# A change to a kernel

A Trainium2 kernel in raw Bass. Each change is traced through the code before it is run; then its result is given, and at the end why.

## The inputs

From the reference program:

~~~python
kernel_name = 'mk_adaln_attn_ffn_d1_seqx_r2_7b9f08'
~~~

The reference program's inputs, by name, type and shape:

~~~text
x: float32 [64, 128, 512]
cond_1024: float32 [64, 512]
L0_cond_W_z: float32 [512, 512]
L0_cond_U_z: float32 [512, 512]
L0_cond_C_z: float32 [512, 512]
L0_cond_b_z: float32 [512]
L0_cond_W_r: float32 [512, 512]
L0_cond_U_r: float32 [512, 512]
L0_cond_C_r: float32 [512, 512]
L0_cond_b_r: float32 [512]
L0_cond_W: float32 [512, 512]
L0_cond_U: float32 [512, 512]
L0_cond_C: float32 [512, 512]
L0_cond_b: float32 [512]
L0_attn_W: float32 [512, 512]
L0_attn_bias: float32 [512]
L0_cond2_weight: float32 [512, 512]
L0_ffn_W_r: float32 [512, 512]
L0_ffn_W_k: float32 [512, 512]
L0_ffn_W_v: float32 [512, 512]
L0_ffn_mu_r: float32 [512]
L0_ffn_mu_k: float32 [512]
~~~

## The kernel

This version passes the check below. Parts that the changes do not touch are left out, as marked.

~~~python
from contextlib import ExitStack
import numpy as np
import concourse.bass as bass
from concourse import mybir
F32 = mybir.dt.float32
F32R = mybir.dt.float32r
F16 = mybir.dt.float16
U32 = mybir.dt.uint32
ALU = mybir.AluOpType
ACT = mybir.ActivationFunctionType
AX_X = mybir.AxisListType.X
RMAX = bass.bass_isa.ReduceOp.max
P = 128
B, T, D = 64, 128, 512
KT = D // P
STEPS = 4
WINDOWS = T // STEPS
N = STEPS * B
HALF = KT // 2
STATE_SCALE = 2.0 ** 14
WEIGHT_TOP = 2.0 ** 14
TINY = 2.0 ** -90
EXPONENT = 0x7F800000
PASSES = ((0, 0), (0, 1), (1, 0))
EPS = 1e-08
YS_SCALE = float(np.float32(1.0) / np.sqrt(np.float32(D)))
# ... lines 27 to 34 stand in the diff
def gru_ffn_kernel(nc, x, weights, small, bias_row, out):
    ctx = ExitStack()
    with ctx:
        def sb(name, shape, dt=F32):
            return ctx.enter_context(nc.sbuf_tensor(name, shape, dt))
        def sem(name):
            return ctx.enter_context(nc.semaphore(name))
        def psum(name, shape):
            return ctx.enter_context(nc.psum_tensor(name, shape, F32))
# ... lines 44 to 49 stand in the diff
        rh_parts = sb("rh_parts", [P, 2, KT, B], F16)
        YW = (STEPS + 1) * B
        scratch = sb("scratch", [P, 5 * KT * N + KT * YW])
        bufs = scratch[:, 0:5 * KT * N].rearrange("p (i k n) -> p i k n", i=5, k=KT)
        rproj, zproj, hproj, x2, raw = (bufs[:, i] for i in range(5))
# ... lines 55 to 61 stand in the diff
        bias_in, bias_sum = work[0:1, 0:D], work[0:1, D:2 * D]
        cond_v = {n: sb("v_" + n, [P, KT, B]) for n in WC}
        ys = sb("ys", [P, KT, B])
        demod = sb("demod", [P, KT, B])
        vec = sb("vec", [P, NVEC, KT])
        rest = sb("rest", [P, NVEC, KT])
        attn_bias = sb("attn_bias", [P, KT])
        wmax = sb("wmax", [P, len(W16)])
        wtop = sb("wtop", [P, len(W16)])
        wpow = sb("wpow", [P, len(W16)])
        wrec = sb("wrec", [P, len(W16)])
        wscale = sb("wscale", [P, len(W16)])
        unscale = sb("unscale", [P, len(W16)])
        zero = sb("zero", [P, 1])
        one = sb("one", [P, 1])
        ps_r, ps_z, ps_c = (psum("ps_" + n, [P, 2, KT, B])[:, 0] for n in "rzc")
# ... lines 78 to 84 stand in the diff
        ysq_done, root_done = sem("ysq_done"), sem("root_done")
        max_done, top_done, pow_done, scale_done = sem("max_done"), sem("top_done"), sem("pow_done"), sem("scale_done")
        w_hi, w_lo = sem("w_hi"), sem("w_lo")
        cleared = sem("cleared")
        r_acc, z_acc, c_acc = sem("r_acc"), sem("z_acc"), sem("c_acc")
        acc = {n: sem(n + "_acc") for n in PRODUCTS}
        taken = {n: sem(n + "_taken") for n in PRODUCTS}
        r_pre, z_pre, c_pre = sem("r_pre"), sem("z_pre"), sem("c_pre")
        r_sig, z_sig, c_tanh = sem("r_sig"), sem("z_sig"), sem("c_tanh")
        rh_full, rh_hi, rh_ready = sem("rh_full"), sem("rh_hi"), sem("rh_ready")
        diff_done, zdiff_done, state_done = sem("diff_done"), sem("zdiff_done"), sem("state_done")
        h_hi, h_ready = sem("h_hi"), sem("h_ready")
        x_hi, x_ready = sem("x_hi"), sem("x_ready")
        x2_done, xs_done, xs_hi, xs_ready = sem("x2_done"), sem("xs_done"), sem("xs_hi"), sem("xs_ready")
        prev_k_tile, mix_k, xk_hi, xk_ready = sem("prev_k_tile"), sem("mix_k"), sem("xk_hi"), sem("xk_ready")
        prev_r_tile, mix_r, xr_hi, xr_ready = sem("prev_r_tile"), sem("mix_r"), sem("xr_hi"), sem("xr_ready")
        y_kept = sem("y_kept")
        relu_sq, kact_hi, kact_ready = sem("relu_sq"), sem("kact_hi"), sem("kact_ready")
        out_ready = sem("out_ready")
        raw_in = [sem(f"raw_in{h}") for h in range(2)]
        res_in = [sem(f"res_in{h}") for h in range(2)]
        out_stored = [sem(f"out_stored{h}") for h in range(2)]
        def wait(eng, semaphore, value):
            if not isinstance(value, int) or value > 0:
                eng.wait_ge(semaphore, value)
        def halves(g, h):
            return 2 * g + h + 1
        def half(buf, h):
            return buf[:, HALF * h:HALF * h + HALF]
        def over_time(a):
            k = a.shape[1]
            return a.unsqueeze(2).broadcast_to([P, k, STEPS, B])
        def by_time(a):
# ... lines 118 to 149 stand in the diff
            def window(g, gru=True, tail=True, proj=True):
                if proj:
                    if tail:
                        sp.wait_ge(kact_ready, halves(g - 1, 1))
                    else:
                        sp.wait_ge(x_ready, halves(g, 1))
                    load_raw(g + 1)
                if tail:
                    for h in range(2):
                        sp.wait_ge(out_ready, halves(g - 1, h))
                        sp.dma_start(out[g - 1][:, HALF * h:HALF * h + HALF], half(x2, h)).then_inc(out_stored[h], 16)
                if gru:
                    for h in range(2):
# ... lines 163 to 171 stand in the diff
            window(WINDOWS - 1, proj=False)
            window(WINDOWS, gru=False, proj=False)
            for h in range(2):
                sp.wait_ge(out_stored[h], 16 * WINDOWS)
        @block.tensor
        def _(pe):
            def tile_product(ps_tile, w, data, m, ks, first, last, **group):
                for k in ks:
                    for i, (wp, dp) in enumerate(PASSES):
                        mm = pe.matmul(ps_tile, w[:, wp, k, m * P:(m + 1) * P], data(dp, k),
# ... lines 182 to 184 left out
            def step_product(ps, w, data, done):
                for m in range(KT):
                    mm = tile_product(ps[:, m], wt[w], data, m, range(KT), True, True)
                mm.then_inc(done, 1)
            def reset_update(g, s):
                wait(pe, h_ready, STEPS * g + s)
                step_product(ps_r, "u_r", lambda dp, k: hist[:, dp, k, (s - 1) % STEPS], r_acc)
                step_product(ps_z, "u_z", lambda dp, k: hist[:, dp, k, (s - 1) % STEPS], z_acc)
            def candidate(g, s):
                pe.wait_ge(rh_ready, STEPS * g + s + 1)
                step_product(ps_c, "u_h", lambda dp, k: rh_parts[:, dp, k], c_acc)
            def by_rows(name, ps, w, data, m):
                mm = tile_product(ps[m // HALF][:, m % HALF], wt[w], data, m, range(KT), True, True)
                if m % HALF == HALF - 1:
                    mm.then_inc(acc[name], 1)
            def by_cols(name, ps, w, data, k):
                for m in range(KT):
                    mm = tile_product(ps[m // HALF][:, m % HALF], wt[w], data, m, [k],
                                      k == 0 and m % HALF == 0, k == KT - 1, skip_group_check=True)
                    if k == KT - 1 and m % HALF == HALF - 1:
                        mm.then_inc(acc[name], 1)
            def parts(buf):
                return lambda dp, k: buf[:, dp, k]
# ... lines 208 to 216 left out
            def hidden_proj(g, ms):
                for m in ms:
                    if m % HALF == 0:
                        wait(pe, taken["zproj"], halves(g, m // HALF))
                    by_rows("hproj", ps_odd, "w_h", parts(x_parts), m)
            def cond(g, ms):
                for m in ms:
                    if m == 0:
                        pe.wait_ge(xs_ready, halves(g - 1, 1))
                    if m % HALF == 0:
                        pe.wait_ge(taken["attn"], halves(g - 1, m // HALF))
                    by_rows("cond", ps_even, "cond", parts(a_parts), m)
            def key(g, ks, gru=True):
                for k in ks:
                    if k == 0:
                        if gru:
                            pe.wait_ge(taken["hproj"], halves(g, 1))
                        else:
                            pe.wait_ge(taken["value"], halves(g - 2, 1))
# ... lines 236 to 248 stand in the diff
                        pe.wait_ge(taken["key"], halves(g - 1, 1))
                    if k % HALF == 0:
                        pe.wait_ge(kact_ready, halves(g - 1, k // HALF))
                    by_cols("value", ps_odd, "value", parts(a_parts), k)
            def reset_proj(g, ms, tail=True):
                for m in ms:
                    if m == 0:
                        pe.wait_ge(x_ready, halves(g + 1, 1))
                    if m % HALF == 0 and tail:
                        pe.wait_ge(taken["gate"], halves(g - 1, m // HALF))
                    if m % HALF == 0 and not tail:
                        wait(pe, taken["rproj"], halves(g, m // HALF))
                    by_rows("rproj", ps_even, "w_r", parts(x_parts), m)
            def update_proj(g, ms, tail=True):
                for m in ms:
                    if m % HALF == 0 and tail:
                        pe.wait_ge(taken["value"], halves(g - 1, m // HALF))
                    if m % HALF == 0 and not tail:
                        wait(pe, taken["hproj"], halves(g, m // HALF))
                    by_rows("zproj", ps_odd, "w_z", parts(x_parts), m)
            def window(g, gru=True, tail=True, proj=True):
# ... lines 270 to 296 left out
                    value(g, range(1, 4))
                if gru:
                    reset_update(g, 3)
                if proj:
                    reset_proj(g, every, tail)
                if gru:
# ... lines 303 to 310 stand in the diff
                        mm = pe.matmul(ps[:, m], w[:, k, m * P:(m + 1) * P], ys[:, k], start=k == 0, stop=k == KT - 1)
                mm.then_inc(cgate_acc, 1)
# ... lines 313 to 339 stand in the diff
            window(WINDOWS, gru=False, proj=False)
        @block.scalar
        def _(act):
            def sigmoid(buf, pre, done, n):
                act.wait_ge(pre, n)
                act.activation(buf, buf, ACT.Sigmoid).then_inc(done, 1)
            def gates(g, s):
                n = STEPS * g + s + 1
                sigmoid(rg, r_pre, r_sig, n)
                sigmoid(zg, z_pre, z_sig, n)
            def tanh(g, s):
                n = STEPS * g + s + 1
                act.wait_ge(c_pre, n)
                act.activation(hc, hc, ACT.Tanh).then_inc(c_tanh, 1)
            def take_attn(q, h):
# ... lines 355 to 357 left out
                for m in range(HALF):
                    a = act.activation(y_now[:, HALF * h + m], ps_even[h][:, m], ACT.Identity,
                                       bias=attn_bias[:, HALF * h + m:HALF * h + m + 1],
                                       scale=unscale[:, W16.index("attn"):W16.index("attn") + 1])
                a.then_inc(taken["attn"], 1)
            def split_hi(dst, src, ready, done, q, h):
                act.wait_ge(ready, halves(q, h))
                act.copy(half(dst[:, 0], h), half(src, h)).then_inc(done, 1)
            def prev(q, h, mu, done, last_reader):
                wait(act, last_reader, halves(q, h))
                if last_reader is x_ready:
                    act.wait_ge(taken["cond"], halves(q, h))
                for m in range(HALF * h, HALF * h + HALF):
                    act.mul(raw[:, m], y_shift[:, m], rest[:, mu, m:m + 1]).then_inc(done, 1)
# ... lines 372 to 378 left out
            def take_gate(q, h):
                act.wait_ge(y_kept, q + 1)
                act.wait_ge(acc["gate"], halves(q, h))
                act.activation(half(y_now, h), ps_even[h][:, :, :], ACT.Sigmoid).then_inc(taken["gate"], 1)
            def split_x(g, h, tail=True):
                act.wait_ge(raw_in[h], 16 * (g + 1))
                if tail:
                    act.wait_ge(acc["gate"], halves(g - 2, 1))
                elif g > 0:
                    act.wait_ge(acc["hproj"], halves(g - 1, 1))
                act.copy(half(x_parts[:, 0], h), half(raw, h)).then_inc(x_hi, 1)
            def window(g, gru=True, tail=True, proj=True):
                q = g - 1
                if gru:
                    gates(g, 0)
                if tail:
                    take_attn(q, 0)
                    take_attn(q, 1)
                    split_hi(a_parts, y_now, xs_done, xs_hi, q, 0)
                    split_hi(a_parts, y_now, xs_done, xs_hi, q, 1)
# ... lines 399 to 414 stand in the diff
                if tail:
                    relu(q, 0)
                    relu(q, 1)
                    split_hi(a_parts, raw, relu_sq, kact_hi, q, 0)
                    split_hi(a_parts, raw, relu_sq, kact_hi, q, 1)
# ... lines 420 to 424 left out
                if gru:
                    tanh(g, 2)
                if proj:
                    split_x(g + 1, 0, tail)
                    split_x(g + 1, 1, tail)
# ... lines 430 to 465 stand in the diff
                pool.tensor_tensor(half(raw, h), half(raw, h), half(raw, h), ALU.mult).then_inc(relu_sq, 1)
            def residual(q, h):
                pool.wait_ge(taken["value"], halves(q, h))
                pool.tensor_tensor(half(x2, h), half(x2, h), half(y_now, h), ALU.add).then_inc(out_ready, 1)
            def window(g):
                for stage_of in (square, residual):
                    for h in range(2):
                        stage_of(g - 1, h)
            with pool.Fori(1, WINDOWS + 1) as g:
                window(g)
        @block.vector
        def _(dve):
            def add_projection(dst, ps, w, name, proj, g, s, acc_sem, done):
                if s == 0:
                    dve.wait_ge(taken[name], halves(g, 1))
# ... lines 481 to 495 stand in the diff
                n = STEPS * g + s + 1
                add_projection(hc, ps_c, "u_h", "hproj", hproj, g, s, c_acc, c_pre)
                dve.wait_ge(c_tanh, n)
                dve.scalar_tensor_tensor(hc, hc, STATE_SCALE, state, ALU.mult, ALU.subtract).then_inc(diff_done, 1)
                dve.wait_ge(diff_done, n)
                dve.wait_ge(z_sig, n)
                dve.tensor_tensor(hc, hc, zg, ALU.mult).then_inc(zdiff_done, 1)
                dve.wait_ge(zdiff_done, n)
                dve.tensor_tensor(state, state, hc, ALU.add).then_inc(state_done, 1)
                dve.wait_ge(state_done, n)
                dve.tensor_copy(hist[:, 0, :, s], state).then_inc(h_hi, 1)
                dve.wait_ge(h_hi, n)
                dve.tensor_tensor(hist[:, 1, :, s], state, hist[:, 0, :, s], ALU.subtract).then_inc(h_ready, 1)
# ... lines 509 to 512 left out
            def take_rproj(g, h):
                take_proj("rproj", g, h, rproj, ps_even, "c_r")
            def take_zproj(g, h):
                take_proj("zproj", g, h, zproj, ps_odd, "c_z")
            def take_hproj(g, h):
                take_proj("hproj", g, h, hproj, ps_odd, "c_h")
            def split_lo(dst, src, hi, done, q, h):
                dve.wait_ge(hi, halves(q, h))
                dve.tensor_tensor(half(dst[:, 1], h), half(src, h), half(dst[:, 0], h).bitcast(F32), ALU.subtract)\
                    .then_inc(done, 1)
# ... lines 523 to 529 left out
            def take_cond(q, h):
                dve.wait_ge(acc["cond"], halves(q, h))
                dve.tensor_tensor(by_time(half(y_now, h)), by_time(ps_even[h]), over_time(half(demod, h)), ALU.mult)\
                    .then_inc(taken["cond"], 1)
            def mix(q, h, mu, prev_tile, done):
                dve.wait_ge(taken["cond"], halves(q, h))
                for m in range(HALF * h, HALF * h + HALF):
                    dve.wait_ge(prev_tile, KT * q + m + 1)
                    d = dve.scalar_tensor_tensor(raw[:, m], y_now[:, m], vec[:, mu, m:m + 1], raw[:, m],
                                                 ALU.mult, ALU.add)
                d.then_inc(done, 1)
            def take_value(q, h):
                dve.wait_ge(acc["value"], halves(q, h))
                dve.wait_ge(taken["gate"], halves(q, h))
                dve.tensor_tensor(half(y_now, h), half(y_now, h), ps_odd[h][:, :, :], ALU.mult)\
                    .then_inc(taken["value"], 1)
            def window(g, gru=True, tail=True, proj=True):
# ... lines 547 to 550 left out
                if tail:
                    style(q, 0)
                    style(q, 1)
                    split_lo(a_parts, y_now, xs_hi, xs_ready, q, 0)
                    split_lo(a_parts, y_now, xs_hi, xs_ready, q, 1)
                if gru:
                    take_hproj(g, 0)
# ... lines 558 to 575 stand in the diff
                    for h in range(2):
                        split_lo(a_parts, raw, kact_hi, kact_ready, q, h)
                if gru:
                    reset(g, 2)
                    update(g, 2)
# ... lines 581 to 590 left out
                if proj:
                    take_rproj(g + 1, 0)
                    take_rproj(g + 1, 1)
                if gru:
                    new_state(g, 3)
# ... lines 596 to 675 stand in the diff
            window(WINDOWS, gru=False, proj=False)
def kernel(**inputs):
    import concourse.bacc as bacc
    from concourse.bass_utils import run_bass_kernel_spmd as run
    f32 = {n: np.ascontiguousarray(a) for n, a in inputs.items()}
# ... lines 681 to 692 left out
    sources = {
        "c_r": ("L0_cond_C_r",), "c_z": ("L0_cond_C_z",), "c_h": ("L0_cond_C",),
        "u_r": ("L0_cond_U_r",), "u_z": ("L0_cond_U_z",), "u_h": ("L0_cond_U",),
        "w_r": ("L0_cond_W_r",), "w_z": ("L0_cond_W_z",), "w_h": ("L0_cond_W",),
        "cond": ("L0_cond2_weight",), "attn": ("L0_attn_W", True),
        "key": ("L0_ffn_W_k", True), "gate": ("L0_ffn_W_r", True), "value": ("L0_ffn_W_v", True),
    }
# ... lines 700 to 705 stand in the diff
    r = run(nc, [arrays], core_ids=[0])
    y = np.asarray(r.results[0]["out"]).reshape(WINDOWS, P, KT, STEPS, B)
    return np.ascontiguousarray(y.transpose(4, 0, 3, 2, 1)).reshape(B, T, D)
~~~

## The check

Each version is built for the chip and then run in the instruction-level simulator with its race detector on. The run must end, and the outputs must be finite and agree with the reference within bounds. A version can fail by a data race, a semaphore race, a deadlock, NaN or inf, wrong values, a read of memory that it has not written, or a refusal by the build. The simulator fills memory that was never written with NaN and refuses most reads of bytes that still belong to an earlier tile.

## Change 1, to the kernel above

~~~diff
--- before.py
+++ after.py
@@ -27,8 +27,11 @@
 W16 = ["attn", "u_r", "u_z", "u_h"]
 W32 = ["cond", "key", "gate", "value", "w_r", "w_z", "w_h"]
 WC = ["c_r", "c_z", "c_h"]
-STAGED = WC + ["attn", "cond", "cond_sq", "u_r", "u_z", "u_h", "key", "gate", "value", "w_r", "w_z", "w_h"]
-SLOTS = 3
+SLOT_OF = {"w_r": 0, "w_z": 1, "u_r": 2, "c_r": 3, "c_z": 0, "u_z": 1, "u_h": 2, "w_h": 3, "c_h": 1,
+           "attn": 2, "cond": 3, "cond_sq": 4, "key": 2, "gate": 3, "value": 2}
+SPLIT_ORDER = ["w_r", "w_z", "u_r", "u_z", "u_h", "w_h", "attn", "cond", "key", "gate", "value"]
+FIRST = 6
+MAX_ORDER = [n for n in SPLIT_ORDER if n in W16]
 B_R, B_Z, B_H, MU_R, MU_K = range(5)
 NVEC = 5
 PRODUCTS = ["attn", "hproj", "cond", "key", "gate", "value", "rproj", "zproj"]
@@ -44,6 +47,8 @@
         wt = {n: sb("w_" + n, [P, 2, KT, D], F32R) for n in W32}
         wt |= {n: sb("w_" + n, [P, 2, KT, D], F16) for n in W16}
         x_parts = sb("x_parts", [P, 2, KT, N], F32R)
+        with nc.sbuf_tensor("stage_ab", [P, 2, KT, D], F32) as stage_ab:
+            pass
         a_parts = sb("a_parts", [P, 2, KT, N], F32R)
         b_parts = sb("b_parts", [P, 2, KT, N], F32R)
         hist = sb("hist", [P, 2, KT, STEPS, B], F16)
@@ -55,7 +60,12 @@
         yy = scratch[:, 5 * KT * N:5 * KT * N + KT * YW].rearrange("p (k n) -> p k n", k=KT)
         y_now = yy[:, :, B:YW]
         y_shift = yy[:, :, 0:N]
-        stage = scratch[:, 0:SLOTS * KT * D].rearrange("p (i k m) -> p i k m", i=SLOTS, k=KT)
+        def rows(first):
+            return scratch[:, first * KT * N:first * KT * N + KT * D].rearrange("p (k m) -> p k m", k=KT)
+        slots = [rows(0), rows(2), stage_ab[:, 0], stage_ab[:, 1], rows(3)]
+        ysq, dvar, droot, dinv, dtmp = (
+            scratch[:, 5 * KT * N + i * KT * B:5 * KT * N + (i + 1) * KT * B].rearrange("p (k b) -> p k b", k=KT)
+            for i in range(5))
         work = sb("work", [P, 4 * KT * B])
         rg, zg, hc, state = (work[:, i * KT * B:(i + 1) * KT * B].rearrange("p (k b) -> p k b", k=KT)
                              for i in range(4))
@@ -78,7 +88,7 @@
         ps_even = [psum(f"ps_even{h}", [P, HALF, N]) for h in range(2)]
         ps_odd = [psum(f"ps_odd{h}", [P, HALF, N]) for h in range(2)]
         small_in = sem("small_in")
-        stage_in = [sem(f"stage_in{i}") for i in range(SLOTS)]
+        stage_in = [sem(f"stage_in{i}") for i in range(max(SLOT_OF.values()))]
         consts_done, bias_done, bias_acc, bias_col = sem("consts_done"), sem("bias_done"), sem("bias_acc"), sem("bias_col")
         cgate_acc, cgate_taken = sem("cgate_acc"), sem("cgate_taken")
         scan_done, sq_done, demod_acc, demod_done = sem("scan_done"), sem("sq_done"), sem("demod_acc"), sem("demod_done")
@@ -118,32 +128,34 @@
             return a.rearrange("p k (t b) -> p k t b", t=STEPS)
         def at_step(a, s):
             return a[:, :, s * B:(s + 1) * B]
-        def slot(name):
-            return STAGED.index(name) % SLOTS
+        def occupants(name):
+            names = list(SLOT_OF)
+            return [n for n in names[:names.index(name)] if SLOT_OF[n] == SLOT_OF[name]]
         def staged(eng, name):
-            i = STAGED.index(name)
-            loads = sum(1 for n in STAGED[i % SLOTS:i + 1:SLOTS] if n != "cond_sq")
-            eng.wait_ge(stage_in[i % SLOTS], 16 * loads)
-            return stage[:, i % SLOTS]
-        split_order = [n for n in STAGED if n in wt]
+            eng.wait_ge(stage_in[SLOT_OF[name]], 16 * (len(occupants(name)) + 1))
+            return slots[SLOT_OF[name]]
         def used_up(eng, name):
             if name in WC:
                 eng.wait_ge(cgate_acc, WC.index(name) + 1)
             elif name == "cond_sq":
                 eng.wait_ge(demod_acc, 1)
             else:
-                eng.wait_ge(w_lo, split_order.index(name) + 1)
+                eng.wait_ge(w_lo, SPLIT_ORDER.index(name) + 1)
+        def weights_split(eng, n):
+            eng.wait_ge(w_hi, n)
+            eng.wait_ge(w_lo, n)
         block = ctx.enter_context(nc.Block())
         @block.sync
         def _(sp):
             sp.dma_start(vec[:, :, :], small[:, 0:NVEC * KT]).then_inc(small_in, 16)
             sp.dma_start(ys[:, :, :], small[:, NVEC * KT:NVEC * KT + KT * B]).then_inc(small_in, 16)
             sp.dma_start(bias_in, bias_row).then_inc(small_in, 16)
-            for i, name in enumerate(STAGED):
-                if name != "cond_sq":
-                    if i >= SLOTS:
-                        used_up(sp, STAGED[i - SLOTS])
-                    sp.dma_start(stage[:, slot(name)], weights[name]).then_inc(stage_in[slot(name)], 16)
+            for h in range(2):
+                sp.dma_start(half(raw, h), x[0][:, HALF * h:HALF * h + HALF]).then_inc(raw_in[h], 16)
+            for name in weights:
+                if occupants(name):
+                    used_up(sp, occupants(name)[-1])
+                sp.dma_start(slots[SLOT_OF[name]], weights[name]).then_inc(stage_in[SLOT_OF[name]], 16)
             def load_raw(g):
                 for h in range(2):
                     sp.dma_start(half(raw, h), x[g][:, HALF * h:HALF * h + HALF]).then_inc(raw_in[h], 16)
@@ -163,9 +175,7 @@
                         if tail:
                             sp.wait_ge(out_stored[h], 16 * g)
                         sp.dma_start(half(x2, h), x[g][:, HALF * h:HALF * h + HALF]).then_inc(res_in[h], 16)
-            for name in STAGED[-SLOTS:]:
-                used_up(sp, name)
-            load_raw(0)
+            used_up(sp, "cond_sq")
             window(0, tail=False)
             with sp.Fori(1, WINDOWS - 1) as g:
                 window(g)
@@ -236,13 +246,13 @@
                     if k % HALF == 0:
                         pe.wait_ge(xk_ready, halves(g - 1, k // HALF))
                     by_cols("key", ps_odd, "key", parts(b_parts), k)
-            def gate(g, ms):
-                for m in ms:
-                    if m == 0:
-                        pe.wait_ge(xr_ready, halves(g - 1, 1))
-                    if m % HALF == 0:
-                        pe.wait_ge(taken["cond"], halves(g - 1, m // HALF))
-                    by_rows("gate", ps_even, "gate", parts(x_parts), m)
+            def gate(g, ks):
+                for k in ks:
+                    if k == 0:
+                        pe.wait_ge(taken["cond"], halves(g - 1, 1))
+                    if k % HALF == 0:
+                        pe.wait_ge(xr_ready, halves(g - 1, k // HALF))
+                    by_cols("gate", ps_even, "gate", parts(x_parts), k)
             def value(g, ks):
                 for k in ks:
                     if k == 0:
@@ -303,8 +313,7 @@
                     candidate(g, 3)
                 if proj:
                     update_proj(g, every, tail)
-            pe.wait_ge(small_in, 48)
-            for name, ps in zip(WC, (ps_r, ps_z, ps_c)):
+            def condition(name, ps):
                 w = staged(pe, name)
                 for m in range(KT):
                     for k in range(KT):
@@ -313,27 +322,46 @@
             pe.wait_ge(consts_done, 3)
             pe.wait_ge(bias_done, 1)
             for m in range(KT):
-                mm = pe.matmul(ps_even[0][:, 0, m:m + 1], bias_sum[:, m * P:(m + 1) * P], one[0:1, :],
+                mm = pe.matmul(ps_odd[1][:, 0, m:m + 1], bias_sum[:, m * P:(m + 1) * P], one[0:1, :],
                                start=True, stop=True)
             mm.then_inc(bias_acc, 1)
-            w = stage[:, slot("cond_sq")]
+            pe.wait_ge(small_in, 48)
+            pe.wait_ge(x_ready, halves(0, 1))
+            weights_split(pe, 1)
+            for m in range(KT):
+                by_rows("rproj", ps_even, "w_r", parts(x_parts), m)
+            condition("c_r", ps_r)
+            weights_split(pe, 2)
+            pe.wait_ge(bias_col, 1)
+            for m in range(KT):
+                by_rows("zproj", ps_odd, "w_z", parts(x_parts), m)
+            condition("c_z", ps_z)
+            condition("c_h", ps_c)
+            weights_split(pe, FIRST)
+            pe.wait_ge(cgate_taken, len(WC))
+            pe.wait_ge(cleared, 2)
+            reset_update(0, 0)
+            hidden_proj(0, range(KT))
+            candidate(0, 0)
+            reset_update(0, 1)
+            candidate(0, 1)
+            reset_update(0, 2)
+            pe.wait_ge(taken["rproj"], halves(0, 0))
             pe.wait_ge(sq_done, 1)
             pe.wait_ge(ysq_done, 2)
+            w = slots[SLOT_OF["cond_sq"]]
             for m in range(KT):
                 for k in range(KT):
-                    mm = pe.matmul(ps_even[1][:, 0, m * B:(m + 1) * B], w[:, k, m * P:(m + 1) * P], rg[:, k],
+                    mm = pe.matmul(ps_even[0][:, 0, m * B:(m + 1) * B], w[:, k, m * P:(m + 1) * P], ysq[:, k],
                                    start=k == 0, stop=k == KT - 1)
             mm.then_inc(demod_acc, 1)
-            pe.wait_ge(w_hi, len(split_order))
-            pe.wait_ge(w_lo, len(split_order))
-            pe.wait_ge(cgate_taken, len(WC))
-            pe.wait_ge(cleared, 3)
-            pe.wait_ge(x_ready, halves(0, 1))
-            for m in range(KT):
-                by_rows("rproj", ps_even, "w_r", parts(x_parts), m)
-            for m in range(KT):
-                by_rows("zproj", ps_odd, "w_z", parts(x_parts), m)
-            window(0, tail=False)
+            candidate(0, 2)
+            reset_update(0, 3)
+            pe.wait_ge(demod_done, 1)
+            reset_proj(0, range(KT), tail=False)
+            candidate(0, 3)
+            update_proj(0, range(KT), tail=False)
+            weights_split(pe, len(SPLIT_ORDER))
             with pe.Fori(1, WINDOWS - 1) as g:
                 window(g)
             window(WINDOWS - 1, proj=False)
@@ -399,16 +427,20 @@
                 if gru:
                     tanh(g, 0)
                 if tail:
-                    for h in range(2):
-                        prev(q, h, MU_K, prev_k_tile, x_ready)
-                        split_hi(b_parts, raw, mix_k, xk_hi, q, h)
-                if gru:
-                    gates(g, 1)
-                if tail:
-                    for h in range(2):
-                        prev(q, h, MU_R, prev_r_tile, xk_ready)
-                    for h in range(2):
-                        split_hi(x_parts, raw, mix_r, xr_hi, q, h)
+                    prev(q, 0, MU_K, prev_k_tile, x_ready)
+                    split_hi(b_parts, raw, mix_k, xk_hi, q, 0)
+                    prev(q, 1, MU_K, prev_k_tile, x_ready)
+                if gru:
+                    sigmoid(rg, r_pre, r_sig, STEPS * g + 2)
+                if tail:
+                    split_hi(b_parts, raw, mix_k, xk_hi, q, 1)
+                    prev(q, 0, MU_R, prev_r_tile, xk_ready)
+                if gru:
+                    sigmoid(zg, z_pre, z_sig, STEPS * g + 2)
+                if tail:
+                    split_hi(x_parts, raw, mix_r, xr_hi, q, 0)
+                    prev(q, 1, MU_R, prev_r_tile, xk_ready)
+                    split_hi(x_parts, raw, mix_r, xr_hi, q, 1)
                     keep_last(q)
                 if gru:
                     tanh(g, 1)
@@ -430,36 +462,59 @@
                 if gru:
                     gates(g, 3)
                     tanh(g, 3)
-            act.wait_ge(small_in, 48)
-            for i, (name, ps, b) in enumerate(zip(WC, (ps_r, ps_z, ps_c), (B_R, B_Z, B_H))):
-                act.wait_ge(cgate_acc, i + 1)
+            def split_weight(name):
+                w = staged(act, name)
+                if name in W16:
+                    i = W16.index(name)
+                    act.wait_ge(scale_done, 2 * MAX_ORDER.index(name) + 1)
+                    act.mul(wt[name][:, 0], w, wscale[:, i:i + 1]).then_inc(w_hi, 1)
+                else:
+                    act.copy(wt[name][:, 0], w).then_inc(w_hi, 1)
+            def condition(name, ps, b):
+                act.wait_ge(cgate_acc, WC.index(name) + 1)
                 for m in range(KT):
                     a = act.activation(cond_v[name][:, m], ps[:, m], ACT.Identity, bias=vec[:, b, m:m + 1])
                 a.then_inc(cgate_taken, 1)
-            act.wait_ge(bias_acc, 1)
-            act.copy(attn_bias[:, :], ps_even[0][:, 0, 0:KT]).then_inc(bias_col, 1)
-            for name in split_order:
-                w = staged(act, name)
-                if name in W16:
-                    i = W16.index(name)
-                    act.wait_ge(scale_done, 2 * i + 1)
-                    act.mul(wt[name][:, 0], w, wscale[:, i:i + 1]).then_inc(w_hi, 1)
-                else:
-                    act.copy(wt[name][:, 0], w).then_inc(w_hi, 1)
-                if name == "u_r":
-                    act.wait_ge(demod_done, 1)
-                    act.activation(hc, zg, ACT.Sqrt).then_inc(root_done, 1)
             split_x(0, 0, tail=False)
             split_x(0, 1, tail=False)
-            window(0, tail=False)
+            split_weight("w_r")
+            split_weight("w_z")
+            act.wait_ge(small_in, 48)
+            act.wait_ge(bias_acc, 1)
+            act.copy(attn_bias[:, :], ps_odd[1][:, 0, 0:KT]).then_inc(bias_col, 1)
+            split_weight("u_r")
+            condition("c_r", ps_r, B_R)
+            condition("c_z", ps_z, B_Z)
+            split_weight("u_z")
+            split_weight("u_h")
+            split_weight("w_h")
+            condition("c_h", ps_c, B_H)
+            gates(0, 0)
+            tanh(0, 0)
+            gates(0, 1)
+            tanh(0, 1)
+            gates(0, 2)
+            split_weight("attn")
+            split_weight("cond")
+            act.wait_ge(demod_done, 1)
+            act.activation(droot, dvar, ACT.Sqrt).then_inc(root_done, 1)
+            split_weight("key")
+            tanh(0, 2)
+            split_weight("gate")
+            split_x(1, 0, tail=False)
+            split_x(1, 1, tail=False)
+            gates(0, 3)
+            split_weight("value")
+            tanh(0, 3)
             with act.Fori(1, WINDOWS - 1) as g:
                 window(g)
             window(WINDOWS - 1, proj=False)
             window(WINDOWS, gru=False, proj=False)
         @block.gpsimd
         def _(pool):
-            for i in range(len(W16)):
-                pool.wait_ge(max_done, i + 1)
+            for n, name in enumerate(MAX_ORDER):
+                i = W16.index(name)
+                pool.wait_ge(max_done, n + 1)
                 pool.partition_all_reduce(wtop[:, i:i + 1], wmax[:, i:i + 1], P, RMAX).then_inc(top_done, 1)
             def square(q, h):
                 pool.wait_ge(taken["key"], halves(q, h))
@@ -481,15 +536,21 @@
                 dve.wait_ge(acc_sem, STEPS * g + s + 1)
                 i = W16.index(w)
                 dve.scalar_tensor_tensor(dst, ps, unscale[:, i:i + 1], at_step(proj, s), ALU.mult, ALU.add).then_inc(done, 1)
-            def reset(g, s):
+            def reset_pre(g, s):
+                add_projection(rg, ps_r, "u_r", "rproj", rproj, g, s, r_acc, r_pre)
+            def reset_mul(g, s):
+                dve.wait_ge(r_sig, STEPS * g + s + 1)
+                dve.tensor_tensor(rg, rg, state, ALU.mult).then_inc(rh_full, 1)
+            def reset_split(g, s):
                 n = STEPS * g + s + 1
-                add_projection(rg, ps_r, "u_r", "rproj", rproj, g, s, r_acc, r_pre)
-                dve.wait_ge(r_sig, n)
-                dve.tensor_tensor(rg, rg, state, ALU.mult).then_inc(rh_full, 1)
                 dve.wait_ge(rh_full, n)
                 dve.tensor_copy(rh_parts[:, 0], rg).then_inc(rh_hi, 1)
                 dve.wait_ge(rh_hi, n)
                 dve.tensor_tensor(rh_parts[:, 1], rg, rh_parts[:, 0], ALU.subtract).then_inc(rh_ready, 1)
+            def reset(g, s):
+                reset_pre(g, s)
+                reset_mul(g, s)
+                reset_split(g, s)
             def update(g, s):
                 add_projection(zg, ps_z, "u_z", "zproj", zproj, g, s, z_acc, z_pre)
             def new_state(g, s):
@@ -558,18 +619,28 @@
                     take_hproj(g, 1)
                     new_state(g, 0)
                 if tail:
-                    for h in range(2):
-                        take_cond(q, h)
-                        mix(q, h, MU_K, prev_k_tile, mix_k)
-                        split_lo(b_parts, raw, xk_hi, xk_ready, q, h)
-                if gru:
-                    reset(g, 1)
+                    take_cond(q, 0)
+                    mix(q, 0, MU_K, prev_k_tile, mix_k)
+                    split_lo(b_parts, raw, xk_hi, xk_ready, q, 0)
+                    take_cond(q, 1)
+                if gru:
+                    reset_pre(g, 1)
+                if tail:
+                    mix(q, 1, MU_K, prev_k_tile, mix_k)
+                if gru:
+                    reset_mul(g, 1)
+                if tail:
+                    split_lo(b_parts, raw, xk_hi, xk_ready, q, 1)
+                if gru:
+                    reset_split(g, 1)
+                if tail:
+                    mix(q, 0, MU_R, prev_r_tile, mix_r)
+                if gru:
                     update(g, 1)
                 if tail:
-                    for h in range(2):
-                        mix(q, h, MU_R, prev_r_tile, mix_r)
-                    for h in range(2):
-                        split_lo(x_parts, raw, xr_hi, xr_ready, q, h)
+                    split_lo(x_parts, raw, xr_hi, xr_ready, q, 0)
+                    mix(q, 1, MU_R, prev_r_tile, mix_r)
+                    split_lo(x_parts, raw, xr_hi, xr_ready, q, 1)
                 if gru:
                     new_state(g, 1)
                 if tail:
@@ -596,80 +667,121 @@
                 if proj:
                     take_zproj(g + 1, 0)
                     take_zproj(g + 1, 1)
+            def largest(name):
+                i = W16.index(name)
+                dve.tensor_reduce(wmax[:, i:i + 1], staged(dve, name).rearrange("p k m -> p (k m)"), AX_X, ALU.max,
+                                  apply_absolute_value=True).then_inc(max_done, 1)
+            def scale(name):
+                i, n = W16.index(name), MAX_ORDER.index(name)
+                dve.wait_ge(top_done, n + 1)
+                dve.tensor_scalar(wtop[:, i:i + 1], wtop[:, i:i + 1], TINY, None, ALU.max).then_inc(pow_done, 1)
+                dve.wait_ge(pow_done, 3 * n + 1)
+                dve.tensor_scalar(wpow[:, i:i + 1].bitcast(U32), wtop[:, i:i + 1].bitcast(U32), EXPONENT, None,
+                                  ALU.bitwise_and).then_inc(pow_done, 1)
+                dve.wait_ge(pow_done, 3 * n + 2)
+                dve.reciprocal(wrec[:, i:i + 1], wpow[:, i:i + 1]).then_inc(pow_done, 1)
+                dve.wait_ge(pow_done, 3 * n + 3)
+                dve.tensor_scalar(wscale[:, i:i + 1], wrec[:, i:i + 1], WEIGHT_TOP, None, ALU.mult).then_inc(scale_done, 1)
+                dve.tensor_scalar(unscale[:, i:i + 1], wpow[:, i:i + 1], 1.0 / (WEIGHT_TOP * STATE_SCALE), None,
+                                  ALU.mult).then_inc(scale_done, 1)
+            def split_weight(name):
+                w, w_split = staged(dve, name), wt[name]
+                dve.wait_ge(w_hi, SPLIT_ORDER.index(name) + 1)
+                if name in W16:
+                    i = W16.index(name)
+                    dve.wait_ge(scale_done, 2 * MAX_ORDER.index(name) + 2)
+                    dve.scalar_tensor_tensor(w_split[:, 1].rearrange("p k m -> p (k m)"),
+                                             w.rearrange("p k m -> p (k m)"), wscale[:, i:i + 1],
+                                             w_split[:, 0].rearrange("p k m -> p (k m)"), ALU.mult, ALU.subtract)\
+                        .then_inc(w_lo, 1)
+                else:
+                    dve.tensor_tensor(w_split[:, 1], w, w_split[:, 0].bitcast(F32), ALU.subtract).then_inc(w_lo, 1)
             dve.memset(zero[:, :], 0.0).then_inc(consts_done, 1)
             dve.memset(one[:, :], 1.0).then_inc(consts_done, 1)
+            dve.memset(hist[:, :, :, STEPS - 1], 0.0).then_inc(cleared, 1)
             dve.wait_ge(small_in, 48)
             dve.tensor_scalar(rest[:, :, :], vec[:, :, :], -1.0, 1.0, ALU.mult, ALU.add).then_inc(consts_done, 1)
             dve.wait_ge(consts_done, 1)
             dve.tensor_tensor_scan(bias_sum, zero[0:1, :].broadcast_to([1, D]), bias_in, 0.0, ALU.add, ALU.add)\
                 .then_inc(bias_done, 1)
-            for name in split_order:
-                w = staged(dve, name)
-                i_split = split_order.index(name)
-                if name == "attn":
-                    for k in range(KT):
-                        d = dve.tensor_tensor_scan(w[:, k], zero[:, :].broadcast_to([P, D]), w[:, k], 0.0, ALU.add, ALU.add)
-                    d.then_inc(scan_done, 1)
-                    dve.wait_ge(scan_done, 1)
-                if name in W16:
-                    i = W16.index(name)
-                    dve.tensor_reduce(wmax[:, i:i + 1], w.rearrange("p k m -> p (k m)"), AX_X, ALU.max,
-                                      apply_absolute_value=True).then_inc(max_done, 1)
-                    dve.wait_ge(top_done, i + 1)
-                    dve.tensor_scalar(wtop[:, i:i + 1], wtop[:, i:i + 1], TINY, None, ALU.max).then_inc(pow_done, 1)
-                    dve.wait_ge(pow_done, 3 * i + 1)
-                    dve.tensor_scalar(wpow[:, i:i + 1].bitcast(U32), wtop[:, i:i + 1].bitcast(U32), EXPONENT, None,
-                                      ALU.bitwise_and).then_inc(pow_done, 1)
-                    dve.wait_ge(pow_done, 3 * i + 2)
-                    dve.reciprocal(wrec[:, i:i + 1], wpow[:, i:i + 1]).then_inc(pow_done, 1)
-                    dve.wait_ge(pow_done, 3 * i + 3)
-                    dve.tensor_scalar(wscale[:, i:i + 1], wrec[:, i:i + 1], WEIGHT_TOP, None, ALU.mult).then_inc(scale_done, 1)
-                    dve.tensor_scalar(unscale[:, i:i + 1], wpow[:, i:i + 1], 1.0 / (WEIGHT_TOP * STATE_SCALE), None,
-                                      ALU.mult).then_inc(scale_done, 1)
-                    dve.wait_ge(scale_done, 2 * i + 2)
-                    dve.wait_ge(w_hi, i_split + 1)
-                    dve.scalar_tensor_tensor(wt[name][:, 1].rearrange("p k m -> p (k m)"),
-                                             w.rearrange("p k m -> p (k m)"), wscale[:, i:i + 1],
-                                             wt[name][:, 0].rearrange("p k m -> p (k m)"), ALU.mult, ALU.subtract)\
-                        .then_inc(w_lo, 1)
-                else:
-                    if name == "cond":
-                        used_up(dve, STAGED[STAGED.index("cond_sq") - SLOTS])
-                        dve.tensor_tensor(stage[:, slot("cond_sq")], w, w, ALU.mult).then_inc(sq_done, 1)
-                        dve.wait_ge(cgate_acc, len(WC))
-                        dve.wait_ge(bias_acc, 1)
-                        dve.tensor_scalar(ys[:, :, :], ys[:, :, :], YS_SCALE, None, ALU.mult).then_inc(ysq_done, 1)
-                        dve.wait_ge(ysq_done, 1)
-                        dve.tensor_tensor(rg, ys[:, :, :], ys[:, :, :], ALU.mult).then_inc(ysq_done, 1)
-                    dve.wait_ge(w_hi, i_split + 1)
-                    dve.tensor_tensor(wt[name][:, 1], w, wt[name][:, 0].bitcast(F32), ALU.subtract).then_inc(w_lo, 1)
-                if name == "u_r":
-                    dve.wait_ge(demod_acc, 1)
-                    dve.tensor_scalar(zg, ps_even[1][:, 0].rearrange("p (k b) -> p k b", k=KT), EPS, None, ALU.add)\
-                        .then_inc(demod_done, 1)
-                    dve.wait_ge(root_done, 1)
-                    dve.reciprocal(state, hc).then_inc(demod_done, 1)
-                    dve.wait_ge(demod_done, 2)
-                    dve.tensor_tensor(hc, state, state, ALU.mult).then_inc(demod_done, 1)
-                    dve.wait_ge(demod_done, 3)
-                    dve.tensor_tensor(hc, hc, zg, ALU.mult).then_inc(demod_done, 1)
-                    dve.wait_ge(demod_done, 4)
-                    dve.tensor_scalar(hc, hc, -0.5, 1.5, ALU.mult, ALU.add).then_inc(demod_done, 1)
-                    dve.wait_ge(demod_done, 5)
-                    dve.tensor_tensor(demod[:, :, :], state, hc, ALU.mult).then_inc(demod_done, 1)
-                    dve.wait_ge(demod_done, 6)
-            dve.wait_ge(w_lo, len(split_order))
-            dve.memset(state, 0.0).then_inc(cleared, 1)
-            dve.memset(hist[:, :, :, STEPS - 1], 0.0).then_inc(cleared, 1)
-            dve.memset(yy[:, :, 0:B], 0.0).then_inc(cleared, 1)
-            dve.wait_ge(cleared, 3)
             split_lo(x_parts, raw, x_hi, x_ready, 0, 0)
             split_lo(x_parts, raw, x_hi, x_ready, 0, 1)
+            split_weight("w_r")
+            split_weight("w_z")
+            largest("u_r")
+            scale("u_r")
+            split_weight("u_r")
+            largest("u_z")
+            scale("u_z")
+            largest("u_h")
+            split_weight("u_z")
+            scale("u_h")
+            dve.wait_ge(cgate_taken, 2)
             take_rproj(0, 0)
             take_rproj(0, 1)
             take_zproj(0, 0)
             take_zproj(0, 1)
-            window(0, tail=False)
+            split_weight("u_h")
+            split_weight("w_h")
+            dve.wait_ge(bias_acc, 1)
+            dve.memset(state, 0.0).then_inc(cleared, 1)
+            dve.wait_ge(cleared, 2)
+            dve.wait_ge(cgate_taken, 3)
+            reset(0, 0)
+            update(0, 0)
+            dve.tensor_scalar(ys[:, :, :], ys[:, :, :], YS_SCALE, None, ALU.mult).then_inc(ysq_done, 1)
+            take_hproj(0, 0)
+            take_hproj(0, 1)
+            new_state(0, 0)
+            dve.wait_ge(ysq_done, 1)
+            dve.tensor_tensor(ysq, ys[:, :, :], ys[:, :, :], ALU.mult).then_inc(ysq_done, 1)
+            w = staged(dve, "attn")
+            for k in range(KT):
+                d = dve.tensor_tensor_scan(w[:, k], zero[:, :].broadcast_to([P, D]), w[:, k], 0.0, ALU.add, ALU.add)
+                if k == HALF - 1:
+                    reset(0, 1)
+                    update(0, 1)
+            d.then_inc(scan_done, 1)
+            dve.wait_ge(scan_done, 1)
+            largest("attn")
+            new_state(0, 1)
+            scale("attn")
+            w = staged(dve, "cond")
+            dve.wait_ge(x_ready, halves(0, 1))
+            dve.tensor_tensor(slots[SLOT_OF["cond_sq"]], w, w, ALU.mult).then_inc(sq_done, 1)
+            reset(0, 2)
+            update(0, 2)
+            split_weight("attn")
+            split_weight("cond")
+            dve.wait_ge(demod_acc, 1)
+            dve.tensor_scalar(dvar, ps_even[0][:, 0].rearrange("p (k b) -> p k b", k=KT), EPS, None, ALU.add)\
+                .then_inc(demod_done, 1)
+            new_state(0, 2)
+            dve.wait_ge(root_done, 1)
+            dve.reciprocal(dinv, droot).then_inc(demod_done, 1)
+            dve.wait_ge(demod_done, 2)
+            dve.tensor_tensor(dtmp, dinv, dinv, ALU.mult).then_inc(demod_done, 1)
+            dve.wait_ge(demod_done, 3)
+            dve.tensor_tensor(dtmp, dtmp, dvar, ALU.mult).then_inc(demod_done, 1)
+            dve.wait_ge(demod_done, 4)
+            dve.tensor_scalar(dtmp, dtmp, -0.5, 1.5, ALU.mult, ALU.add).then_inc(demod_done, 1)
+            dve.wait_ge(demod_done, 5)
+            dve.tensor_tensor(demod[:, :, :], dinv, dtmp, ALU.mult).then_inc(demod_done, 1)
+            dve.wait_ge(demod_done, 6)
+            split_weight("key")
+            split_lo(x_parts, raw, x_hi, x_ready, 1, 0)
+            split_lo(x_parts, raw, x_hi, x_ready, 1, 1)
+            reset(0, 3)
+            update(0, 3)
+            split_weight("gate")
+            take_rproj(1, 0)
+            take_rproj(1, 1)
+            new_state(0, 3)
+            take_zproj(1, 0)
+            take_zproj(1, 1)
+            split_weight("value")
+            dve.memset(yy[:, :, 0:B], 0.0).then_inc(cleared, 1)
+            dve.wait_ge(cleared, 3)
             with dve.Fori(1, WINDOWS - 1) as g:
                 window(g)
             window(WINDOWS - 1, proj=False)
@@ -700,6 +812,7 @@
     for name, source in sources.items():
         arrays["raw_" + name] = weight(*source)
     nc = bacc.Bacc("TRN2", target_bir_lowering=False, num_devices=1)
+    sources = {n: sources[n] for n in SLOT_OF if n in sources}
     dram = {n: nc.dram_tensor(n, a.shape, F32, kind="ExternalInput").ap() for n, a in arrays.items()}
     out = nc.dram_tensor("out", (WINDOWS, P, KT, N), F32, kind="ExternalOutput").ap()
     gru_ffn_kernel(nc, dram["x"], {n: dram["raw_" + n] for n in sources}, dram["small"], dram["bias_row"], out)
~~~

### Trace

1. Hunks, in order.
- `STAGED` and `SLOTS` become `SLOT_OF` (slots 0-4), `SPLIT_ORDER`, `FIRST` and `MAX_ORDER`.
- `stage_ab` is opened and closed before `a_parts` and `b_parts`.
- `slots` use scratch rows 0, 2, 3 and the two halves of `stage_ab`. `ysq, dvar, droot, dinv, dtmp` go into `yy`.
- `stage_in` has 4 semaphores. The SP loads `raw` first, then the weights.
- PE `gate` becomes column-wise in `ps_even`.
- The prologues of PE, ACT and DVE are unrolled by hand. Bias goes to `ps_odd[1]`, demod to `ps_even[0]`.
- ACT and DVE window bodies interleave step 1 with the mixes.
- The host reorders `sources` by `SLOT_OF`.

2. Geometry. KT\*N = 1024 elements and KT\*D = 2048. Slot 0 is rproj+zproj, slot 1 is hproj+x2, slot 4 is x2+raw, ending at 5120 = 5\*1024. The five small buffers take 5\*256 = 1280 = KT\*YW, exactly `yy`. `stage_ab` is 16 KiB per partition; `a_parts` and `b_parts` are 8 KiB each. Freed and re-taken, it adds nothing to the total, and its halves coincide with them. `max(SLOT_OF.values())` is 4, so `stage_in` covers 0-3; slot 4 (`cond_sq`) is never loaded. The index is legal.

3. Do the loads overwrite live slots? Order is w_r, w_z, u_r, c_r, c_z (w_lo 1), u_z (2), u_h (3), w_h (cgate_acc 1), c_h (w_lo 4), attn (5), cond (6), key (7), gate (8), value (9). DVE splits in exactly `SPLIT_ORDER`, and each split waits on `w_hi`, so w_lo covers the ACT reader too. DVE's square of cond is issued before the cond split. Counts: slot 1 waits are 16, 32, 48; slot 2 goes up to 80. Each next load follows the previous readers, so no wait can be met by a foreign increment.

4. Scaling counters. `MAX_ORDER` is u_r, u_z, u_h, attn. DVE calls `largest` in that order and the pool follows it. `scale` uses 3n of `pow_done` and 2n of `scale_done`, in the same order. ACT waits 1, 3, 5, 7. `unscale` of attn is the eighth increment, and DVE waits 8 before w_lo 7, which PE's `weights_split(11)` covers.

5. Projections land on slots. `take_rproj(0)` and `take_zproj(0)` write slot 0 after `cgate_taken` 2: c_z has been read. `take_hproj(0)` writes slot 1 after `cgate_taken` 3: c_h has been read. The write of `cond_sq` covers x2 (upper slot 1) and raw; it comes after `cgate_taken` 3 and `dve.wait_ge(x_ready, halves(0, 1))`, hence after ACT's copy of raw. SP's next raw and x2 loads follow `used_up(sp, "cond_sq")`, that is demod_acc 1.

6. Work aliases. `bias_sum` is partition 0 of hc and state. The state memset waits `bias_acc` 1. `bias_in` was read by the scan before rg is written. PE waits `cleared` 2: the hist and state memsets are the first two increments on DVE, and the yy memset is far later, so the meaning is fixed. ys is scaled only after `cgate_taken` 3.

7. PSUM. Bias is in `ps_odd[1]`; zproj waits `bias_col`. Condition results sit in ps_r/z/c, and `reset_update(0,0)` waits `cgate_taken` 3. Demod writes `ps_even[0]` after `taken["rproj"]` 1, DVE reads it after demod_acc, and `reset_proj` waits `demod_done` 1. No same-bank pair is open.

8. Deadlock in the early prologue? DVE's split u_z needs w_hi 4; ACT first needs cgate_acc 1 and 2; PE gives c_z after w_lo 2 and bias_col. `largest("u_h")` needs the u_h load, gated by w_lo 3. c_h then loads at w_lo 4, and PE's c_h gives cgate_acc 3. PE's wait for 6 splits is met: DVE needs only ACT's u_h and w_h, which precede ACT's `condition("c_h")`. It flows.

9. Middle. DVE: reset(0,0), take_hproj, new_state(0,0), scans with reset(0,1) between, new_state(0,1), scale attn, cond square, reset(0,2). ACT does gates(0,2) before attn, and attn's scale does not depend on that. PE issues reset_update(0,2), then demod, then candidate(0,2). DVE's dvar comes before new_state(0,2). ACT sqrt and key come before tanh(0,2); key needs w_lo 7 only. All are met.

10. End. SP needs w_lo 9 for value before `load_raw(1)`. DVE splits key before `split_lo(..., 1, ...)`. ACT's split_x(1) needs raw_in 32 and acc hproj 2. PE reset_proj waits x_ready 4, given before DVE's reset(0,3). candidate(0,3) follows reset_proj, while DVE takes rproj before new_state(0,3). `tanh(0,3)` follows value's split, loaded at w_lo 9. No cycle.

11. `yy` reuse. demod_done 6 is waited before the memset of `yy[:, :, 0:B]`. take_attn of window 1 writes y_now; attention needs the state of step 3, which comes after dvar, dinv and dtmp are finished. take_attn's own waits are left out. a_parts and b_parts are first written after `xs_done` and `mix_k`, later than DVE's split of value and gate.

12. Gate by columns. `first` is true at k = 0, m even: one clearing matmul per bank. The other m overwrites where bits are clear, which the Trainium skill's PSUM page gives as the rule for first_mm issued once per bank. Clearing both banks is preceded by `taken["cond"]` halves(g-1,1). The range k 0-1 needs xr_ready half 0, and 2-3 half 1. Two increments of acc gate come at k = 3, so counts hold. The group flags' body is left out, but key takes the same form.

13. Window interleave, trip g=1, q=0. ACT: K0 prev, b0 hi, K1 prev, sigmoid r, b1 hi, R0 prev, sigmoid z, x0 hi, R1 prev, x1 hi. DVE: cond0, K0 mix, b0 lo, cond1, r pre, K1 mix, r mul, b1 lo, r split, R0 mix, z pre, x0 lo, R1 mix, x1 lo. Each ACT wait has its DVE source earlier and vice versa. R0 prev overwrites raw half 0 after xk_ready 1. R1 waits xk_ready 2. Tile counts stay 1-4, and the middle trips add 4. Of these, the last window drops only gru parts.

14. One question remains. `reset_pre(g, 1)` now sits before xk_ready's second half, so PE must issue reset_update(g,1) before key k=2. That order is in lines left out, so it cannot be closed from print. x_parts overwritten by x0 hi: DVE's take_hproj precedes the mix, so PE's reads are over.

15. Weighing. No fault was found. The riskiest new access is `cond_sq` over x2 and raw, closed by `dve.wait_ge(x_ready, halves(0, 1))` with `cgate_taken` 3. The residual risks are PE's unseen order (a deadlock) and the simulator's treatment of the freed `stage_ab`. The forecast is a pass.

Verdict before the run: it passes the check (chance of passing: 82 in 100).

### Result

The version passed the check.

## Why change 1 passed

A near version deadlocked:

~~~text
DeadlockException: Deadlock detected!
simulate(): machine quiescent with 54 timeline(s) still parked — deadlock:
  core 0 I-3292: parked on SemWait { wait: SyncWait { sync_type: semaphore, id: 120, ant_name: Some("scale_done"), wait_mode: sem_ge_imm, wait_value: Some(7), wait_reg: None }, receive_overhead_ns: 8 }
  core 0 I-3580: parked on SemWait { wait: SyncWait { sync_type: semaphore, id: 117, ant_name: Some("max_done"), wait_mode: sem_ge_imm, wait_value: Some(4), wait_reg: None }, receive_overhead_ns: 35 }
[cut]
~~~

From that version to this one:

~~~diff
--- before.py
+++ after.py
@@ -491,10 +491,10 @@
             condition("c_h", ps_c, B_H)
             gates(0, 0)
-            split_weight("attn")
             tanh(0, 0)
             gates(0, 1)
-            split_weight("cond")
             tanh(0, 1)
             gates(0, 2)
+            split_weight("attn")
+            split_weight("cond")
             act.wait_ge(demod_done, 1)
             act.activation(droot, dvar, ACT.Sqrt).then_inc(root_done, 1)
~~~

The easiest place to break the unrolled prologue is where the ACT queue meets `split_weight("attn")`. It waits `scale_done` for `2 * MAX_ORDER.index(name) + 1`, which is 7 for attn. Only the DVE's `scale("attn")` supplies that. It stands after `largest("attn")`, `new_state(0, 0)` and `new_state(0, 1)`, and each `new_state` waits `c_tanh`, for 1 and then 2. Only ACT's `tanh(0, 0)` and `tanh(0, 1)` raise `c_tanh`.

In this version ACT issues both tanh calls and `gates(0, 2)` before `split_weight("attn")`, so every value attn needs can arrive. `gates(0, 2)` needs `reset(0, 2)` and `update(0, 2)`, which need no ACT split of attn or cond.

The near version put `split_weight("attn")` ahead of `tanh(0, 0)`. ACT stops at `scale_done` 7 and the DVE stops in `new_state(0, 0)`. So `largest("attn")`, the fourth `max_done`, never runs. The message shows both ends: a wait on `scale_done` 7 and one on `max_done` 4, the Pool's. The DVE's own parked wait is in the cut part, so its place is likely, read from the code.

Each queue runs in its program order, and the printed code shows that these waits cross. The Trainium skill's page on debugging hangs names unsatisfiable semaphore waits as a usual cause.

On a chip. No chip run of this version is shown, and a pass in the simulator leaves that open.

The trace in hindsight. The forecast was right. Step 9 decided it: it set ACT's `gates(0,2)` before attn and noted that attn's scale does not depend on it. It did not spell out the edge that broke the near version, `new_state(0, 0)` needing `tanh(0, 0)` before `largest("attn")`; "All are met" covers it without the `c_tanh` values. Steps 11, 12 and 14 rested partly on left-out lines. The result settles, for the simulator, the unseen PE order of step 14 and the reuse of the freed `stage_ab`.

To carry over. When a prologue is interleaved by hand over several in-order queues, take each wait and list everything the producing engine must pass before its increment. Then check that none of it needs an instruction placed later on the waiting queue.
